# A change to a kernel

A Trainium2 kernel in raw Bass. Each change is traced through the code before it is run; then its result is given, and at the end why.

## The inputs

From the reference program:

~~~python
kernel_name = 'mk_gps_d2_gnn_r8_13fd0c'
~~~

The reference program's inputs, by name, type and shape:

~~~text
x: float32 [1250, 512]
src: int32 [21250]
dst: int32 [21250]
edge_attr_8: float32 [21250, 8]
L0_gnn_Wq: float32 [512, 512]
L0_gnn_bq: float32 [512]
L0_gnn_Wk: float32 [512, 512]
L0_gnn_bk: float32 [512]
L0_gnn_Wv: float32 [512, 512]
L0_gnn_bv: float32 [512]
L0_gnn_Wo: float32 [512, 512]
L0_gnn_bo: float32 [512]
L0_gnn_ln_att_g: float32 [512]
L0_gnn_ln_att_b: float32 [512]
L0_gnn_ln_ff_g: float32 [512]
L0_gnn_ln_ff_b: float32 [512]
L0_gnn_W1: float32 [1024, 512]
L0_gnn_b1: float32 [1024]
L0_gnn_W2: float32 [512, 1024]
L0_gnn_b2: float32 [512]
L0_mix_Wq: float32 [512, 512]
L0_mix_Wk: float32 [512, 512]
L0_mix_Wv: float32 [512, 512]
L0_mix_W1: float32 [512, 512]
L0_mix_W2: float32 [512, 512]
L0_ffn_W_f: float32 [1024, 512]
L0_ffn_b_f: float32 [512]
L0_ffn_W_i: float32 [1024, 512]
L0_ffn_b_i: float32 [512]
L0_ffn_W_c: float32 [1024, 512]
L0_ffn_b_c: float32 [512]
L0_ffn_W_o: float32 [1024, 512]
L0_ffn_b_o: float32 [512]
L1_gnn_W1: float32 [512, 256]
L1_gnn_b1: float32 [256]
L1_gnn_W2: float32 [256, 512]
L1_gnn_b2: float32 [512]
L1_mix_Wq: float32 [512, 512]
L1_mix_bq: float32 [512]
L1_mix_Wk: float32 [512, 512]
L1_mix_bk: float32 [512]
L1_mix_Wv: float32 [512, 512]
L1_mix_bv: float32 [512]
L1_mix_Wo: float32 [512, 512]
L1_mix_bo: float32 [512]
L1_ffn_Wr0: float32 [512, 4]
L1_ffn_W1_0: float32 [4, 512, 256]
L1_ffn_b1_0: float32 [4, 256]
L1_ffn_W2_0: float32 [4, 256, 512]
L1_ffn_b2_0: float32 [4, 512]
L1_ffn_Wr1: float32 [512, 8]
L1_ffn_W1_1: float32 [8, 512, 256]
L1_ffn_b1_1: float32 [8, 256]
L1_ffn_W2_1: float32 [8, 256, 512]
L1_ffn_b2_1: float32 [8, 512]
~~~

## The kernel

This version passes the check below. Parts that the changes do not touch are left out, as marked.

~~~python
from contextlib import ExitStack, contextmanager
import numpy as np
import concourse.bass as bass
from concourse import mybir
F32 = mybir.dt.float32
F16 = mybir.dt.float16
BF16 = mybir.dt.bfloat16
I32 = mybir.dt.int32
ALU = mybir.AluOpType
ACT = mybir.ActivationFunctionType
AX = mybir.AxisListType
RMAX = bass.bass_isa.ReduceOp.max
P = 128
# ... lines 14 to 16 left out
KC = C // P
# ... lines 18 to 20 left out
COLS = [(a, min(512, NP - a)) for a in range(0, NP, 512)]
H, D = 8, 64
# ... lines 23 to 25 left out
ST = (EP + RT * (P - 1)) // P
FIELDS = 3 + H
BIG = 1.0e38
# ... lines 29 to 36 left out
        self.chained = 0
        self.used = []
    @contextmanager
    def semaphore(self, name):
        handle = self.nc.alloc_semaphore(name=name)
        self.used.append(handle)
        yield handle
# ... lines 44 to 48 left out
    def link(self, eng, ins):
        self.chained += 1
        ins.then_inc(self.dve_chain, 1)
        eng.wait_ge(self.dve_chain, self.chained)
def feature_major(ap, k=KC):
    return ap.rearrange("p (k n) -> p k n", k=k)
def products(g, name, groups, evacuate, by="vector", loads=(), ring=4):
    nc = g.nc
    with ExitStack() as ctx:
# ... lines 58 to 61 left out
        block = ctx.enter_context(nc.Block())
# ... lines 63 to 72 left out
        def empty(eng):
            for n, terms in enumerate(groups):
                eng.wait_ge(summed, n + 1)
                rows, cols = terms[0][0].shape[-1], terms[0][1].shape[-1]
# ... lines 77 to 79 left out
            def _(dve):
                empty(dve)
        else:
            @block.scalar
            def _(act):
                empty(act)
        if loads:
            @block.sync
            def _(sp):
                for dst, src in loads:
                    sp.dma_start(dst, src).then_inc(loaded, 16)
                sp.wait_ge(loaded, 16 * len(loads))
# ... lines 92 to 95 left out
        def _(sp):
            for dst, src in pairs:
                sp.dma_start(dst, src).then_inc(moved, 16)
            sp.wait_ge(moved, 16 * len(pairs))
def on_vector(g, steps):
    with g.nc.Block(no_gpsimd_drain=True) as block:
        @block.vector
        def _(dve):
            for make in steps:
                g.link(dve, make(dve))
def on_scalar(g, name, steps):
    with g.nc.Block(no_gpsimd_drain=True) as block:
        @block.scalar
        def _(act):
            for make in steps:
                make(act)
def transposes(g, name, blocks, dst_of, dtype=F32, per_bank=4, by="vector"):
    nc = g.nc
    ident = g.ident if dtype == F32 else g.ident_bf
    m = blocks[0].shape[-1]
    batches = [blocks[i:i + per_bank] for i in range(0, len(blocks), per_bank)]
    with ExitStack() as ctx:
        banks = [ctx.enter_context(nc.psum_tensor(f"{name}_bank{i}", [P, per_bank, P], dtype)) for i in range(3)]
        turned = ctx.enter_context(g.semaphore(f"{name}_turned"))
        copied = ctx.enter_context(g.semaphore(f"{name}_copied"))
        block = ctx.enter_context(nc.Block(no_gpsimd_drain=True))
        @block.tensor
        def _(pe):
            for j, batch in enumerate(batches):
                if j >= 3:
                    pe.wait_ge(copied, j - 2)
                for i, src in enumerate(batch):
                    last = pe.transpose(banks[j % 3][0:m, i, :], src, ident[:, :])
                last.then_inc(turned, 1)
# ... lines 130 to 140 left out
            def _(dve):
                copy_out(dve)
        else:
            @block.scalar
            def _(act):
                copy_out(act)
# ... lines 147 to 169 left out
        def _(dve):
            dve.wait_ge(cut, 4)
            dve.tensor_copy(g.ident_bf[:, :], g.ident[:, :])
            dve.tensor_copy(g.numbers_f[:, :], g.numbers[:, :])
            dve.tensor_copy(g.place_f[:, :], g.place[:, :])
def layer_norm(g, name, src, dst, gain=None, shift=None, loads=(), sq=None):
    nc = g.nc
    with ExitStack() as ctx:
        mean = [ctx.enter_context(nc.psum_tensor(f"{name}_mean{c}", [P, 512], F32)) for c in range(len(COLS))]
        var = [ctx.enter_context(nc.psum_tensor(f"{name}_var{c}", [P, 512], F32)) for c in range(len(COLS))]
        if sq is None:
            sq = ctx.enter_context(nc.sbuf_tensor(f"{name}_sq", [P, KC, NP], F32))
# ... lines 182 to 191 left out
        block = ctx.enter_context(nc.Block())
# ... lines 193 to 237 left out
            def _(sp):
                for d, s in loads:
                    sp.dma_start(d, s).then_inc(loaded, 16)
                sp.wait_ge(loaded, 16 * len(loads))
# ... lines 242 to 246 left out
def where(n):
    m, c = divmod(n, len(COLS))
    return m, slice(COLS[c][0], COLS[c][0] + COLS[c][1])
def tables(g, name, x, weights, biases, outs, relu=False, loads=()):
# ... lines 251 to 253 left out
    with ExitStack() as ctx:
        bank = [ctx.enter_context(nc.psum_tensor(f"{name}_bank{i}", [P, 512], F32)) for i in range(4)]
# ... lines 256 to 258 left out
        stored = [ctx.enter_context(g.semaphore(f"{name}_stored{i}")) for i in range(4)]
        loaded = ctx.enter_context(g.semaphore(f"{name}_loaded"))
        block = ctx.enter_context(nc.Block())
        @block.tensor
        def _(pe):
            for n, (i, r) in enumerate(jobs):
                if n >= 4:
                    pe.wait_ge(emptied, n - 3)
                for k in range(KC):
                    mm = pe.matmul(bank[n % 4][:, 0:width], x[:, k, r * P:(r + 1) * P], weights[i][:, k, :],
                                   start=(k == 0), stop=(k == KC - 1))
                mm.then_inc(summed, 1)
# ... lines 271 to 292 left out
def sort_edges(g, src_d, dst_d, attr_d, src_by_tile_d, table, tile_node, edge, pos_i):
    nc = g.nc
    with ExitStack() as ctx:
        def sb(name, shape, dt=F32):
            return ctx.enter_context(nc.sbuf_tensor(name, shape, dt))
        src_i = sb("src_i", [P, ET], I32)
        part_i = sb("part_i", [P, 2, ET], I32)
        lo = sb("lo", [P, ET])
# ... lines 301 to 318 left out
        before = sb("before", [P, RT])
# ... lines 320 to 326 left out
        KT = 21
# ... lines 328 to 337 left out
            def _(sp):
                sp.dma_start(src_i[:, :], src_d).then_inc(edges_in, 16)
                sp.dma_start(dst_i[:, :], dst_d).then_inc(edges_in, 16)
                sp.dma_start(attr[:, :, :], attr_d).then_inc(edges_in, 16)
# ... lines 342 to 361 left out
            def _(pool):
                pool.memset(blank[:, :, 0:1], 255.0)
                pool.memset(blank[:, :, 1:2].bitcast(I32), NP - 1)
                pool.memset(blank[:, :, 2:], 0.0)
# ... lines 366 to 373 left out
            def _(sp):
                sp.dma_start(table.rearrange("(p t) f -> p (t f)", p=P),
                             blank[:, :, :].rearrange("p t f -> p (t f)")).then_inc(blanked, 16)
                load_keys(sp, 0)
                load_keys(sp, 1)
                sp.wait_ge(blanked, 16)
            @block.tensor
            def _(pe):
                for t in range(ET):
                    q = t % per_bank
                    mm = pe.matmul(bank[t // per_bank][:, q * RT:(q + 1) * RT], is_lo[:, t, :],
                                   is_hi_bf[:, t, :], start=True, stop=True)
                    if q == per_bank - 1 or t == ET - 1:
                        mm.then_inc(counted, 1)
# ... lines 388 to 398 left out
        with ExitStack() as inner:
            bank = inner.enter_context(nc.psum_tensor("node_bank", [P, 2, 512], F32))
            summed = inner.enter_context(g.semaphore("node_summed"))
            block = inner.enter_context(nc.Block(no_gpsimd_drain=True))
            @block.tensor
            def _(pe):
                pe.matmul(bank[:, 0, 0:RT], g.ones[:, :], total[:, :], start=True, stop=True)
                pe.matmul(bank[:, 1, 0:RT], g.below[:, :], total[:, :], start=True,
                          stop=True).then_inc(summed, 1)
# ... lines 408 to 444 left out
        with ExitStack() as inner:
            bank = [inner.enter_context(nc.psum_tensor(f"pick_bank{i}", [P, 512], F32)) for i in range(banks_n)]
            turn_bank = [bank[banks_n - 3 + i][:, :].bitcast(BF16).rearrange("p (a n) -> p a n", n=P) for i in range(3)]
# ... lines 448 to 467 left out
            def _(act):
                for j in range(turns_n):
                    n = min(per_turn, ET - j * per_turn)
                    act.wait_ge(lo_turned, j + 1)
                    act.activation(is_lo_t[:, j * per_turn:j * per_turn + n, :], turn_bank[j % 3][:, 0:n, :],
                                   ACT.Copy).then_inc(lo_copied, 1)
            @block.sync
            def _(sp):
                for i in range(2, len(chunks)):
                    sp.wait_ge(ranked, i - 1)
                    load_keys(sp, i)
# ... lines 479 to 503 left out
def scatter_and_tables(g, d, edge, pos_i, table, x, xn, z, sq, feat, rows, fold, wh, q_sb, outs, scale, h_scale):
    nc = g.nc
    NC = len(COLS)
    R = 3
# ... lines 508 to 512 left out
    GROUPS = T0 + 3 * RT
    AHEAD = 4
    SLOT = (2, 0, 1)
    with ExitStack() as s0:
        def sb(n, shape, dt=F32):
            return s0.enter_context(nc.sbuf_tensor(f"st_{n}", shape, dt))
        def sem(n):
            return s0.enter_context(g.semaphore(f"st_{n}"))
# ... lines 521 to 528 left out
        bank = [s0.enter_context(nc.psum_tensor(f"st_bank{i}", [P, 512], F32)) for i in range(2)] + mean[0:2]
# ... lines 530 to 535 left out
        stored = [sem(f"stored{i}") for i in range(R)]
# ... lines 537 to 542 left out
        block = s0.enter_context(nc.Block())
# ... lines 544 to 577 left out
        def _(pe):
# ... lines 579 to 593 left out
            def group(n):
# ... lines 595 to 605 left out
                elif n < V0:
                    m, cs = where(n - K0)
# ... lines 608 to 683 left out
        def _(act):
            def squares(layer, src):
                for c, (a, n) in enumerate(COLS):
                    act.wait_ge(s_centred, layer * NC + c + 1)
                    act.activation(sq[:, :, a:a + n], src[:, :, a:a + n], ACT.Square).then_inc(s_squared, 1)
            def roots(layer):
                for c, (a, n) in enumerate(COLS):
                    act.wait_ge(s_eps, layer * NC + c + 1)
                    act.activation(rstd[:, a:a + n], rstd[:, a:a + n], ACT.Sqrt).then_inc(s_root, 1)
            def mix(n):
# ... lines 694 to 696 left out
                elif n < V0:
                    m, cs = where(n - K0)
# ... lines 699 to 701 left out
                else:
                    to = fold[:, n - F0, :]
                act.activation(to, bank[n % 4][:, 0:to.shape[-1]], ACT.Copy).then_inc(mix_out, 1)
            squares(0, xn)
# ... lines 706 to 713 left out
            act.wait_ge(w_in, 16 * len(loads))
            act.wait_ge(s_scaled, 2 * NC)
            for k in range(KC):
                act.activation(z[:, k, :], z[:, k, :], ACT.Identity, scale=gain[:, k:k + 1],
                               bias=shift[:, k:k + 1]).then_inc(z_done, 1)
            for n in range(K0, T0):
                mix(n)
# ... lines 721 to 727 stand in the diff
    PARTS = 4
    PT = ST // PARTS
# ... lines 730 to 737 stand in the diff
            return s0.enter_context(nc.sbuf_tensor(f"sm_{n}", shape, dt))
        def sem(n):
            return s0.enter_context(g.semaphore(f"sm_{n}"))
        k_rows, spread = sb("k_rows", [P, R, C]), sb("spread", [P, 2, 4 * P])
        lo_turn = sb("lo_turn", [PT, PARTS, P], BF16)
        context = sb("context", [P, KC, C])
        small, kmax, ksum = sb("small", [P, 3, RT]), sb("kmax", [P, KC]), sb("ksum", [P, 2, KC])
        y = feature_major(v[:, :, :].rearrange("p k n -> p (k n)"))
        v_rows = v[:, :, :].rearrange("p k n -> p (k n)").rearrange("p (r c) -> p r c", r=RT)
        ring = [s0.enter_context(nc.psum_tensor(f"sm_ring{i}", [P, 512], F32)) for i in range(RING)]
        q_bank = [s0.enter_context(nc.psum_tensor(f"sm_q_bank{i}", [P, 512], F32)) for i in range(3)]
        lo_bank = s0.enter_context(nc.psum_tensor("sm_lo_bank", [P, 512], F32))
        passed, free, multiplied = sem("passed"), sem("free"), sem("multiplied")
        gathered = [sem(f"gathered{i}") for i in range(R)]
        tiled = [sem(f"tiled{i}") for i in range(PARTS)]
        split, turned, turn_out, marks, marked, expanded = (sem("split"), sem("turned"), sem("turn_out"),
# ... lines 754 to 766 stand in the diff
        def due(t):
            return min(GROUPS, max(0, (t - 12) * GROUPS // (ST - 16)))
        @block.gpsimd
        def _(pool):
            for t in range(ST):
                if t % PT == 0:
# ... lines 773 to 775 left out
                pool.indirect_dma_start(k_rows[:, t % R, :], None, k_table,
                                        bass.IndirectOffsetOnAxis(ap=dst[:, t:t + 1], axis=0)
                                        ).then_inc(gathered[t % R], 16)
        @block.sync
        def _(sp):
            for i in range(PARTS):
                ts = slice(i * PT, (i + 1) * PT)
                sp.dma_start(sorted_e[:, ts, :], by_tile[:, ts, :]).then_inc(tiled[i], 16)
            sp.wait_ge(split, PARTS)
            sp.dma_start(sorted_e[:, :, :].rearrange("p t f -> p (t f)"),
                         table.rearrange("(p t) f -> p (t f)", p=P)).then_inc(sorted_in, 16)
            for i in range(PARTS):
                ts = slice(i * PT, (i + 1) * PT)
                sp.wait_ge(free, (i + 1) * PT)
                sp.dma_start(s_table.rearrange("(t p) h -> p t h", p=P)[:, ts, :],
                             score[:, ts, :]).then_inc(score_out, 16)
# ... lines 792 to 794 left out
        def _(pe):
            def mix(n):
                if n >= RING:
                    pe.wait_ge(*emptied(n - RING))
                bank = ring[n % RING]
                if n < KT:
                    pe.wait_ge(q_scaled, n - QT + 1)
                    for k in range(KC):
                        mm = pe.transpose(bank[:, k * P:(k + 1) * P], rows[:, n - QT, k * P:(k + 1) * P], g.ident[:, :])
                elif n < C0:
                    pe.wait_ge(k_exp, KC + 1)
                    for k in range(KC):
                        mm = pe.transpose(bank[:, k * P:(k + 1) * P], feat[:, k, (n - KT) * P:(n - KT + 1) * P],
                                          g.ident[:, :])
                elif n < A0:
                    pe.wait_ge(kt_out, RT)
                    for r in range(RT):
# ... lines 812 to 824 stand in the diff
                pe.wait_ge(split, i + 1)
                if i >= 1:
                    pe.wait_ge(marked, i * PT // 4)
                pe.transpose(lo_bank[0:PT, 0:P], lo[:, i * PT:(i + 1) * PT], g.ident[:, :]).then_inc(turned, 1)
            def spread_lo(u):
                if u * 4 % PT == 0:
                    turn(u * 4 // PT)
                    pe.wait_ge(turn_out, u * 4 // PT + 1)
                elif u >= 1:
                    pe.wait_ge(marked, u)
                for t in range(4 * u, 4 * u + 4):
                    i, j = divmod(t, PT)
                    mm = pe.matmul(lo_bank[:, (t % 4) * P:(t % 4 + 1) * P],
                                   g.ident_bf[0:PT, j:j + 1].broadcast_to([PT, P]), lo_turn[:, i, :],
# ... lines 839 to 842 left out
            for t in range(ST):
# ... lines 844 to 849 left out
                pe.matmul(q_bank[t % 3][:, :], spread[:, t // 4 % 2, (t % 4) * P:(t % 4 + 1) * P],
                          q_sb[:, bass.ds(node * C, C)], start=True, stop=True).then_inc(expanded, 1)
# ... lines 852 to 858 left out
        def _(act):
# ... lines 860 to 883 left out
            for m in range(KC):
                act.wait_ge(k_max, m + 1)
                act.activation(feat[:, m, 0:N], feat[:, m, 0:N], ACT.Exp, bias=kmax[:, m:m + 1],
                               accum_out=ksum[:, 0, m:m + 1]).then_inc(k_exp, 1)
            act.wait_ge(q_inv, 1)
            for r in range(RT):
                act.activation(rows[:, r, :], rows[:, r, :], ACT.Copy, scale=small[:, 2, r:r + 1]).then_inc(q_scaled, 1)
            done = 0
            for t in range(ST):
                if t % 4 == 0 and t + 4 < ST and (t + 4) % PT == 0:
                    turn_out_of((t + 4) // PT)
                while done < min(A0, due(t)):
                    mix(done)
                    done += 1
            while done < A0:
# ... lines 899 to 901 left out
        def _(dve):
            def part(i):
                ts = slice(i * PT, (i + 1) * PT)
                dve.wait_ge(tiled[i], 16)
                dve.tensor_copy(lo[:, ts], sorted_e[:, ts, 0])
                dve.tensor_copy(dst[:, ts], sorted_e[:, ts, 2].bitcast(I32)).then_inc(split, 1)
            def mark(u):
                dve.wait_ge(marks, u + 1)
                if u >= 2:
                    dve.wait_ge(expanded, 4 * (u - 1))
# ... lines 912 to 931 stand in the diff
            for r in range(RT):
                dve.tensor_reduce(small[:, 0, r:r + 1], rows[:, r, :], AX.X, ALU.max, negate=True).then_inc(q_max, 1)
            for i in range(1, PARTS):
                part(i)
            mark(0)
            for m in range(KC):
                dve.tensor_reduce(kmax[:, m:m + 1], feat[:, m, 0:N], AX.X, ALU.max, negate=True).then_inc(k_max, 1)
            done = 0
            for t in range(ST):
# ... lines 941 to 945 left out
                dve.tensor_tensor(k_rows[:, i, :], q_bank[t % 3][:, :], k_rows[:, i, :],
                                  ALU.mult).then_inc(multiplied, 1)
                dve.wait_ge(multiplied, t + 1)
                dve.tensor_reduce(score[:, t, :], k_rows[:, i, :].rearrange("p (h d) -> p h d", h=H), AX.X,
                                  ALU.add).then_inc(free, 1)
                if t == 2:
                    dve.wait_ge(q_exp, RT)
                    g.link(dve, dve.reciprocal(small[:, 2, :], small[:, 1, :]))
                    dve.tensor_scalar(small[:, 2, :], small[:, 2, :], float(C) ** -0.5, None,
                                      ALU.mult).then_inc(q_inv, 1)
                if t == 8:
                    dve.wait_ge(k_exp, KC)
                    dve.reciprocal(ksum[:, 1, :], ksum[:, 0, :]).then_inc(k_inv, 1)
                    dve.memset(feat[:, :, N:], 0.0).then_inc(k_exp, 1)
                while done < due(t - 3):
                    mix(done)
                    done += 1
# ... lines 963 to 1075 stand in the diff
    ON_DVE = 5
    PARTS = 4
    PT = ST // PARTS
    W = C + H
    with ExitStack() as s0:
        def sb(n, shape, dt=F32):
            return s0.enter_context(nc.sbuf_tensor(f"at_{n}", shape, dt))
        def sem(n):
            return s0.enter_context(g.semaphore(f"at_{n}"))
        rows = sb("rows", [P, R, C])
        onehot, apart = sb("onehot", [P, R, P]), sb("apart", [P, R, P])
        minus_lo, one = sb("minus_lo", [P, ST]), sb("one", [P, 1])
        banks = [s0.enter_context(nc.psum_tensor(f"at_bank{i}", [P, 1024], F32)) for i in range(4)]
        passed, cleared, scaled, marked, squared = (sem("passed"), sem("cleared"), sem("scaled"), sem("marked"),
                                                    sem("squared"))
        summed, added = sem("summed"), sem("added")
        gathered = [sem(f"gathered{i}") for i in range(R)]
        loaded = sem("loaded")
        weighed = [sem(f"weighed{i}") for i in range(PARTS)]
        block = s0.enter_context(nc.Block())
        @block.sync
        def _(sp):
            for i in range(PARTS):
                ts = slice(i * PT, (i + 1) * PT)
                sp.dma_start(weight[:, ts, :],
                             p_table.rearrange("(t p) h -> p t h", p=P)[:, ts, :]).then_inc(weighed[i], 16)
            for dst, src in loads:
                sp.dma_start(dst, src).then_inc(loaded, 16)
            sp.wait_ge(loaded, 16 * len(loads))
        @block.gpsimd
        def _(pool):
            for t in range(ST):
                if t >= R:
                    wait_apart(pool, passed, summed, t - R + 1)
                pool.indirect_dma_start(rows[:, t % R, :], None, v_table,
                                        bass.IndirectOffsetOnAxis(ap=dst[:, t:t + 1], axis=0)
                                        ).then_inc(gathered[t % R], 16)
# ... lines 1113 to 1147 left out
            def add(t):
                node = dve.value_load(tile_node[0:1, t:t + 1], min_val=0, max_val=RT - 1)
                dve.wait_ge(summed, t + 1)
                if t >= 1:
                    dve.wait_ge(added, t)
                at = acc[:, bass.ds(node * W, W)]
                dve.tensor_tensor(at, at, banks[t % 4][:, 0:W], ALU.add).then_inc(added, 1)
# ... lines 1155 to 1172 left out
def kernel_body(nc, d, out):
    g = Ctx(nc)
    with ExitStack() as life:
        def sb(name, shape, dt=F32, scope=life):
            return scope.enter_context(nc.sbuf_tensor(name, shape, dt))
        def dram(name, shape, dt=F32):
            return nc.dram_tensor(name, shape, dt).ap()
        g.dve_chain = life.enter_context(nc.semaphore("dve_chain"))
        g.ident = sb("ident", [P, P])
# ... lines 1182 to 1191 left out
        tile_node = sb("tile_node", [1, ST], I32)
        lo_t = sb("lo_t", [P, ST])
        dst_t = sb("dst_t", [P, ST], I32)
        k_table = dram("k_table", (NP, C))
# ... lines 1196 to 1198 left out
        table = dram("edge_table", (ST * P, FIELDS))
        s_table = dram("s_table", (ST * P, H))
        p_table = dram("p_table", (ST * P, H))
# ... lines 1202 to 1206 left out
        with ExitStack() as s0:
# ... lines 1208 to 1212 left out
                def _(pool):
                    pool.iota(tile_i[:, :], pattern=[[1, ST]], base=0, channel_multiplier=0)
            on_vector(g, [lambda dve: dve.tensor_copy(g.tile_numbers[:, :], tile_i[:, :])])
            sort_edges(g, d["src"], d["dst"], d["attr"], d["src_by_tile"], table, tile_f, edge, pos_i)
            on_vector(g, [lambda dve: dve.tensor_copy(tile_node[:, :], tile_f[:, :])])
        x = sb("x", [P, KC, NP])
        xn = sb("xn", [P, KC, NP])
        g.end_phase()
        front = ExitStack()
        q_sb = sb("q_sb", [P, RT * C], scope=front)
        z, sq, feat = [sb(n, [P, KC, NP], scope=front) for n in ("z", "sq", "feat")]
        wh = sb("wh", [P, KC * GATES * C], scope=front)
        mix_rows = wh[:, 0:RT * C].rearrange("p (r c) -> p r c", r=RT)
        fold = wh[:, RT * C:RT * C + KC * C].rearrange("p (k n) -> p k n", k=KC)
        scatter_and_tables(g, d, edge, pos_i, table, x, xn, z, sq, feat, mix_rows, fold, wh, q_sb, [k_table, v_table],
                           scale, h_scale)
        g.end_phase()
# ... lines 1230 to 1239 stand in the diff
        w1 = sb("w1", [P, KC, HID], scope=att)
        wo_w2 = sb("wo_w2", [P, HID // P * C], scope=att)
        columns = sb("columns", [P, 24 + M16], scope=att)
        late = sb("late", [P, KC * GATES * C], scope=att)
        flat = lambda w: w[:, :, :].rearrange("p k n -> p (k n)")
        with ExitStack() as s0:
            weight = sb("weight_t", [P, ST, H], scope=s0)
            attend(g, lo_t, dst_t, tile_node, v_table, p_table, weight, agg,
# ... lines 1248 to 1252 left out
        rows_and_lstm(g, d, x, xn, agg, wo_w2[:, :], w1, columns, late,
# ... lines 1254 to 1256 left out
        layer_1(g, d, x, xn, lo_t, dst_t, tile_node, r_table, chosen_0, chosen_1, out)
W = 256
# ... lines 1259 to 1274 left out
def rows_and_lstm(g, d, x, h, acc, wo_w2, w1, columns, late, spare_rows, spare_column, scale, h_scale):
    nc = g.nc
    with ExitStack() as s0:
        def sb(name, shape, dt=F32):
            return s0.enter_context(nc.sbuf_tensor(name, shape, dt))
        def sem(name):
            return s0.enter_context(g.semaphore(f"l_{name}"))
# ... lines 1282 to 1297 left out
        turn = acc[:, 0:16 * 2 * SPREAD].rearrange("p (a q g e) -> p a q g e", a=2, q=2, g=GATES)
# ... lines 1299 to 1304 left out
        def scratch(c):
            room = xp[:, c % 2, :, :].rearrange("p m n -> p (m n)").rearrange("p (k n) -> p k n", n=W)
# ... lines 1307 to 1321 left out
        block = s0.enter_context(nc.Block(no_gpsimd_drain=True))
# ... lines 1323 to 1354 left out
        def _(pe):
# ... lines 1356 to 1397 left out
            def norm_step(c, i):
                hid, feat, sq = scratch(c)
# ... lines 1400 to 1409 left out
            def source(c, stage, second=False):
                hid, feat, sq = scratch(c)
# ... lines 1412 to 1428 left out
            def rows(par, q, k, first=False, signal=None):
# ... lines 1430 to 1503 left out
        def _(act):
            def rows_step(c, i):
                hid, feat, sq = scratch(c)
                cs = slice(c * W, (c + 1) * W)
# ... lines 1508 to 1593 left out
        def _(dve):
            def rows_step(c, i):
                hid, feat, sq = scratch(c)
                cs = slice(c * W, (c + 1) * W)
# ... lines 1598 to 1765 left out
def layer_1(g, d, x, xn, lo_t, dst_t, tile_node, r_table, chosen_0, chosen_1, out):
# ... lines 1767 to 1769 left out
    with ExitStack() as s0:
        def sb(name, shape, dt=F32, scope=s0):
            return scope.enter_context(nc.sbuf_tensor(name, shape, dt))
# ... lines 1773 to 1803 left out
        def add(dve, n, bank):
            m, cs = where(n)
            return dve.tensor_tensor(x[:, m, cs], bank, x[:, m, cs], ALU.add)
# ... lines 1807 to 1815 left out
        experts(g, 1, 8, xn, later, chosen_1, None, x=x, out=out)
def graph_and_attention(g, d, s0, x, xn, lo_t, dst_t, tile_node, r_table, w1, b1, r, acc, wq, wk, wv, bk, bv, bq, bo,
# ... lines 1818 to 1820 left out
    NC = len(COLS)
# ... lines 1822 to 1825 left out
    GROUPS = F0 + KC * NC
    def sb(n, shape, dt=F32):
        return s0.enter_context(nc.sbuf_tensor(f"ga_{n}", shape, dt))
    def sem(n):
        return s0.enter_context(g.semaphore(f"ga_{n}"))
    rows = sb("rows", [P, SLOTS, W])
# ... lines 1832 to 1835 left out
    ring = [s0.enter_context(nc.psum_tensor(f"ga_ring{i}", [P, 512], F32)) for i in range(4)]
    r_summed, r_ready, r_stored = sem("r_summed"), sem("r_ready"), sem("r_stored")
    r_added = sem("r_added")
    passed, ready, summed, added = sem("passed"), sem("ready"), sem("summed"), sem("added")
    gathered = [sem(f"gathered{i}") for i in range(SLOTS)]
    cleared, product, q_out, taken = sem("cleared"), sem("product"), sem("q_out"), sem("taken")
    q_exp, q_done, k_biased, k_exp, k_done = sem("q_exp"), sem("q_done"), sem("k_biased"), sem("k_exp"), sem("k_done")
    inv_eps, inv_done, o_done = sem("inv_eps"), sem("inv_done"), sem("o_done")
    x_added, wo_in = sem("x_added"), sem("wo_in")
    block = s0.enter_context(nc.Block())
# ... lines 1846 to 1860 left out
    def _(pool):
        wait_apart(pool, passed, cleared, 1)
        wait_apart(pool, passed, r_stored, 16 * RT)
        for t in range(ST):
            if t >= SLOTS:
                wait_apart(pool, passed, summed, t - SLOTS + 1)
            pool.indirect_dma_start(rows[:, t % SLOTS, 0:256], None, r_table,
                                    bass.IndirectOffsetOnAxis(ap=dst_t[:, t:t + 1], axis=0)
                                    ).then_inc(gathered[t % SLOTS], 16)
    @block.sync
    def _(sp):
        for i in range(RT):
            sp.wait_ge(r_ready, i + 1)
            sp.dma_start(r_table[i * P:(i + 1) * P, :], r[:, i, :]).then_inc(r_stored, 16)
        sp.wait_ge(product, K0)
        sp.dma_start(wo[:, :, :].rearrange("p k n -> p (k n)"), d["a_Wo"]).then_inc(wo_in, 16)
        sp.wait_ge(r_stored, 16 * RT)
        sp.wait_ge(wo_in, 16)
# ... lines 1879 to 1970 left out
        def add(t):
            node = dve.value_load(tile_node[0:1, t:t + 1], min_val=0, max_val=RT - 1)
            dve.wait_ge(summed, t + 1)
            if t >= 1:
                dve.wait_ge(added, t)
            at = acc[:, bass.ds(node * W, W)]
            dve.tensor_tensor(at, at, tile_bank[t % 4][:, 0:W], ALU.add).then_inc(added, 1)
# ... lines 1978 to 2049 left out
    def sb(name, shape):
        return scope.enter_context(g.nc.sbuf_tensor(f"e{level}_{name}", shape, F32))
# ... lines 2052 to 2060 left out
def experts(g, level, n_e, src, tiles, chosen_d, dst, next_loads=(), x=None, out=None):
# ... lines 2062 to 2065 left out
        def sb(name, shape, dt=F32):
            return s0.enter_context(nc.sbuf_tensor(f"e{level}_{name}", shape, dt))
        prob, mask = sb("prob", [P, RT, n_e]), sb("mask", [P, RT, n_e])
        left, eq, prio = sb("left", [P, RT, n_e]), sb("eq", [P, RT, n_e]), sb("prio", [P, n_e])
        one = sb("one", [P, RT])
# ... lines 2071 to 2080 left out
        own_sem = {n: s0.enter_context(g.semaphore(f"e{level}_{n}")) for n in ("shifted", "raised", "own_in", "b2_summed")}
        with nc.psum_tensor(f"e{level}_b2_bank", [P, 512], F32) as b2_bank, nc.Block(no_gpsimd_drain=True) as choosing:
            @choosing.tensor
            def _(pe):
                pe.wait_ge(own_sem["own_in"], 1)
                pe.matmul(b2_bank[0:K, :], g.ident[0:n_e, 0:K], b2[:, :], start=True, stop=False)
                for e in range(n_e):
                    for f in range(F):
                        mm = pe.matmul(b2_bank[0:K, :], own_b1[:, e, f, :], w2[:, e, f, :], start=False,
                                       stop=(e == n_e - 1 and f == F - 1))
                mm.then_inc(own_sem["b2_summed"], 1)
            @choosing.scalar
            def _(act):
                act.wait_ge(own_sem["shifted"], 1)
                act.activation(prob[:, :, :], prob[:, :, :], ACT.Exp).then_inc(own_sem["raised"], 1)
                act.wait_ge(own_sem["b2_summed"], 1)
                act.activation(b2_rest[:, :], b2_bank[0:K, :], ACT.Copy)
# ... lines 2098 to 2114 left out
                                  ALU.subtract).then_inc(own_sem["shifted"], 1)
# ... lines 2116 to 2135 left out
        sem = {n: s0.enter_context(g.semaphore(f"e{level}_{n}")) for n in
               ("turned", "shares_in", "sent", "hidden", "relu", "weighed", "summed", "stored",
                "next", "out")}
        chosen_in = [[s0.enter_context(g.semaphore(f"e{level}_chosen{i}{j}")) for j in range(n_e // 2)]
                     for i in range(2)]
        block = s0.enter_context(nc.Block(no_gpsimd_drain=True))
# ... lines 2142 to 2148 left out
                    sp.wait_ge(sem["weighed"], (c - 1) * n_e)
# ... lines 2150 to 2158 left out
                    sp.wait_ge(sem["stored"], c + 1)
# ... lines 2160 to 2178 left out
                    pe.wait_ge(sem["stored"], c)
# ... lines 2180 to 2185 left out
                pe.wait_ge(sem["weighed"], n + 1)
# ... lines 2187 to 2194 left out
                mm.then_inc(sem["turned"], 1)
# ... lines 2196 to 2203 left out
                act.wait_ge(sem["turned"], i + 1)
# ... lines 2205 to 2210 left out
                    act.wait_ge(sem["weighed"], n - 1)
# ... lines 2212 to 2225 left out
                                  ALU.mult).then_inc(sem["weighed"], 1)
# ... lines 2227 to 2233 left out
                    ins.then_inc(sem["stored"], 1)
# ... lines 2235 to 2249 left out
    src = np.full(EP, NP - 1, np.int32)
    src[:E] = a["src"]
    dst = np.zeros(EP, np.int32)
# ... lines 2253 to 2295 left out
~~~

## The check

Each version is built for the chip and then run in the instruction-level simulator with its race detector on. The run must end, and the outputs must be finite and agree with the reference within bounds. A version can fail by a data race, a semaphore race, a deadlock, NaN or inf, wrong values, a read of memory that it has not written, or a refusal by the build. The simulator fills memory that was never written with NaN and refuses most reads of bytes that still belong to an earlier tile.

## Change 1, to the kernel above

~~~diff
--- before.py
+++ after.py
@@ -721,7 +721,7 @@
 def wait_apart(eng, passed, sem, value):
     eng.wait_ge(sem, value)
     eng.sem_inc(passed, 1)
-def scores_and_mix(g, table, s_table, sorted_e, lo, dst, tile_node, k_table, q_sb, score, x, xn, rows, feat, v, fold, qt):
+def scores_and_mix(g, table, s_table, sorted_e, lo, dst, tile_node, k_table, q_sb, score, xn, rows, feat, v, qt):
     nc = g.nc
     NC = len(COLS)
     R = 4
@@ -730,8 +730,7 @@
     QT, KT = 0, RT
     C0 = KT + RT
     A0 = C0 + KC
-    G0 = A0 + KC * NC
-    GROUPS = G0 + KC * NC
+    GROUPS = A0 + KC * NC
     RING = 4
     with ExitStack() as s0:
         def sb(n, shape, dt=F32):
@@ -754,13 +753,13 @@
                                                             sem("marks"), sem("marked"), sem("expanded"))
         sorted_in, score_out = sem("sorted_in"), sem("score_out")
         product, cleared = sem("product"), sem("cleared")
-        qt_out, kt_out, c_out, y_out, x_out = [sem(n) for n in ("qt_out", "kt_out", "c_out", "y_out", "x_out")]
+        qt_out, kt_out, c_out, y_out = [sem(n) for n in ("qt_out", "kt_out", "c_out", "y_out")]
         q_max, q_exp, q_inv, q_scaled = sem("q_max"), sem("q_exp"), sem("q_inv"), sem("q_scaled")
-        k_max, k_exp, k_inv, x_y = sem("k_max"), sem("k_exp"), sem("k_inv"), sem("x_y")
+        k_max, k_exp, k_inv = sem("k_max"), sem("k_exp"), sem("k_inv")
         block = s0.enter_context(nc.Block())
         by_tile = table.rearrange("(t p) f -> p t f", p=P)
-        first = [QT, KT, C0, A0, G0, GROUPS]
-        outs = [qt_out, kt_out, c_out, y_out, x_out]
+        first = [QT, KT, C0, A0]
+        outs = [qt_out, kt_out, c_out, y_out]
         def emptied(n):
             s = max(i for i in range(len(outs)) if first[i] <= n)
             return outs[s], n - first[s] + 1
@@ -812,13 +811,10 @@
                         mm = pe.matmul(bank[:, :], rows[:, r, (n - C0) * P:(n - C0 + 1) * P], v_rows[:, r, :],
                                        start=(r == 0), stop=(r == RT - 1))
                 else:
-                    m, cs = where(n - A0 if n < G0 else n - G0)
+                    m, cs = where(n - A0)
                     pe.wait_ge(c_out, KC)
-                    if n >= G0:
-                        pe.wait_ge(y_out, KC * NC)
-                    w, src = (context, qt) if n < G0 else (fold, y)
                     for k in range(KC):
-                        mm = pe.matmul(bank[:, 0:cs.stop - cs.start], w[:, k, m * P:(m + 1) * P], src[:, k, cs],
+                        mm = pe.matmul(bank[:, 0:cs.stop - cs.start], context[:, k, m * P:(m + 1) * P], qt[:, k, cs],
                                        start=(k == 0), stop=(k == KC - 1))
                 mm.then_inc(product, 1)
             def turn(i):
@@ -912,20 +908,11 @@
                 dve.tensor_scalar(spread[:, u % 2, :], lo_bank[:, :], g.place_f[:, 0:1], None,
                                   ALU.is_equal).then_inc(marked, 1)
             def mix(n):
-                if A0 <= n < G0:
+                if n >= A0:
                     m, cs = where(n - A0)
                     dve.wait_ge(product, n + 1)
                     dve.tensor_tensor(y[:, m, cs], ring[n % RING][:, 0:cs.stop - cs.start], xn[:, m, cs],
                                       ALU.add).then_inc(y_out, 1)
-                elif n >= G0:
-                    m, cs = where(n - G0)
-                    if n == G0:
-                        dve.wait_ge(y_out, KC * NC)
-                    dve.tensor_tensor(x[:, m, cs], x[:, m, cs], y[:, m, cs], ALU.add).then_inc(x_y, 1)
-                    dve.wait_ge(product, n + 1)
-                    dve.wait_ge(x_y, n - G0 + 1)
-                    dve.tensor_tensor(x[:, m, cs], ring[n % RING][:, 0:cs.stop - cs.start], x[:, m, cs],
-                                      ALU.add).then_inc(x_out, 1)
             dve.memset(small[:, 1, :], 0.0)
             dve.memset(ksum[:, 0, :], 0.0).then_inc(cleared, 1)
             part(0)
@@ -963,113 +950,131 @@
             while done < GROUPS:
                 mix(done)
                 done += 1
-def running_max(g, tag, score, start, peak, openness):
+def softmax_and_mix(g, sorted_e, score, table, s_table, p_table, room, x, y, fold):
     nc = g.nc
-    back = tag == "back"
-    turn = (lambda ap: ap[:, ::-1]) if back else (lambda ap: ap)
-    with ExitStack() as ctx:
-        def sb(name, shape):
-            return ctx.enter_context(nc.sbuf_tensor(f"{tag}_{name}", shape, F32))
-        penalty = sb("penalty", [P, H, ST])
-        ends = sb("ends", [P, 2, H])
-        ends_t = sb("ends_t", [H, 2, P])
-        state = sb("state", [H, P])
-        carry_t = sb("carry_t", [H, P])
-        carry = sb("carry", [P, H])
-        on_vector(g, [
-            lambda dve: dve.tensor_copy(penalty[:, :, :], start[:, :].unsqueeze(1).broadcast_to([P, H, ST])),
-            lambda dve: dve.memset(penalty[:, :, 0:1], -BIG),
-            lambda dve: dve.tensor_tensor_scan(peak[:, :, :].rearrange("p h t -> p (h t)"),
-                                               penalty[:, :, :].rearrange("p h t -> p (h t)"),
-                                               score[:, :, :].rearrange("p h t -> p (h t)"),
-                                               0.0, ALU.add, ALU.max),
-            lambda dve: dve.tensor_tensor_scan(openness[:, :], start[:, :], start[:, :], 0.0, ALU.min, ALU.min),
-            lambda dve: dve.tensor_copy(ends[:, 0, :], peak[:, :, ST - 1]),
-            lambda dve: dve.tensor_copy(ends[:, 1, :], openness[:, ST - 1:ST].broadcast_to([P, H])),
-        ])
-        transposes(g, f"{tag}_ends", [ends[:, 0, :], ends[:, 1, :]], lambda j, n: ends_t[:, :, :])
-        shifted = turn(carry_t[:, :])
-        on_vector(g, [
-            lambda dve: dve.tensor_tensor_scan(state[:, :], turn(ends_t[:, 1, :]), turn(ends_t[:, 0, :]),
-                                               -BIG, ALU.add, ALU.max),
-            lambda dve: dve.memset(carry_t[:, :], -BIG),
-            lambda dve: dve.tensor_copy(shifted[:, 1:P], state[:, 0:P - 1]),
-        ])
-        with nc.psum_tensor(f"{tag}_carry_bank", [P, H], F32) as bank, \
-                g.semaphore(f"{tag}_carry_turned") as turned, nc.Block(no_gpsimd_drain=True) as block:
-            @block.tensor
-            def _(pe):
-                pe.transpose(bank[:, :], carry_t[:, :], g.ident[0:H, 0:H]).then_inc(turned, 1)
-            @block.vector
-            def _(dve):
-                dve.wait_ge(turned, 1)
-                g.link(dve, dve.tensor_copy(carry[:, :], bank[:, :]))
-                g.link(dve, dve.tensor_tensor(penalty[:, :, :],
-                                              openness[:, :].unsqueeze(1).broadcast_to([P, H, ST]),
-                                              carry[:, :].unsqueeze(2).broadcast_to([P, H, ST]), ALU.add))
-                dve.tensor_tensor(peak[:, :, :], peak[:, :, :], penalty[:, :, :], ALU.max)
-def segment_softmax_weights(g, sorted_e, score, table, s_table, p_table, room):
-    nc = g.nc
-    with ExitStack() as ctx:
-        def sb(name, shape, dt=F32):
-            return ctx.enter_context(nc.sbuf_tensor(name, shape, dt))
-        key = sb("key", [P, ST + 2])
-        edge_key_i = sb("edge_key_i", [P, 2], I32)
-        start_f = sb("start_f", [P, ST])
-        start_b = sb("start_b", [P, ST])
-        open_f = sb("open_f", [P, ST])
-        open_b = sb("open_b", [P, ST])
+    NC = len(COLS)
+    GROUPS, RING = KC * NC, 6
+    with ExitStack() as s0:
+        def sb(n, shape, dt=F32):
+            return s0.enter_context(nc.sbuf_tensor(f"sx_{n}", shape, dt))
+        def sem(n):
+            return s0.enter_context(g.semaphore(f"sx_{n}"))
+        key, edge_key_i = sb("key", [P, ST + 2]), sb("edge_key_i", [P, 2], I32)
+        start, opened = sb("start", [P, 2, ST]), sb("opened", [P, 2, ST])
         s_f = sb("s_f", [P, H, ST])
         s_b, peak_f, peak_b = [
             room[:, :, :].rearrange("p k n -> p (k n)")[:, i * H * ST:(i + 1) * H * ST].rearrange("p (h t) -> p h t", h=H)
             for i in range(3)]
-        weight = sb("weight", [P, ST, H])
-        rows = table.rearrange("(p t) f -> p t f", p=P)
-        with g.semaphore("key_cleared") as cleared, g.semaphore("keys_in") as keys_in, nc.Block() as block:
-            @block.vector
-            def _(dve):
-                dve.memset(edge_key_i[:, :], -1).then_inc(cleared, 1)
-            @block.sync
-            def _(sp):
-                sp.wait_ge(cleared, 1)
-                sp.dma_start(edge_key_i[1:P, 0:1].bitcast(F32), rows[0:P - 1, ST - 1, 1:2],
-                             allow_slow_non_contiguous=True).then_inc(keys_in, 16)
-                sp.dma_start(edge_key_i[0:P - 1, 1:2].bitcast(F32), rows[1:P, 0, 1:2],
-                             allow_slow_non_contiguous=True).then_inc(keys_in, 16)
-                sp.dma_start(score[:, :, :].rearrange("p t h -> p (t h)"),
-                             s_table.rearrange("(p t) h -> p (t h)", p=P)).then_inc(keys_in, 16)
-                sp.wait_ge(keys_in, 48)
-        on_vector(g, [
-            lambda dve: dve.tensor_copy(key[:, 1:ST + 1], sorted_e[:, :, 1].bitcast(I32)),
-            lambda dve: dve.tensor_copy(key[:, 0:1], edge_key_i[:, 0:1]),
-            lambda dve: dve.tensor_copy(key[:, ST + 1:ST + 2], edge_key_i[:, 1:2]),
-            lambda dve: dve.tensor_tensor(start_f[:, :], key[:, 1:ST + 1], key[:, 0:ST], ALU.not_equal),
-            lambda dve: dve.tensor_tensor(start_b[:, ::-1], key[:, 1:ST + 1], key[:, 2:ST + 2], ALU.not_equal),
-            lambda dve: dve.tensor_scalar(start_f[:, :], start_f[:, :], -BIG, None, ALU.mult),
-            lambda dve: dve.tensor_scalar(start_b[:, :], start_b[:, :], -BIG, None, ALU.mult),
-            lambda dve: dve.scalar_tensor_tensor(s_f[:, :, :], score[:, :, :].rearrange("p t h -> p h t"),
-                                                 float(D) ** -0.5,
-                                                 sorted_e[:, :, 3:3 + H].rearrange("p t h -> p h t"),
-                                                 ALU.mult, ALU.add),
-            lambda dve: dve.tensor_copy(s_b[:, :, ::-1], s_f[:, :, :]),
-        ])
-        running_max(g, "forth", s_f, start_f, peak_f, open_f)
-        running_max(g, "back", s_b, start_b, peak_b, open_b)
-        on_vector(g, [
-            lambda dve: dve.tensor_tensor(peak_f[:, :, :], peak_f[:, :, :], peak_b[:, :, ::-1], ALU.max),
-            lambda dve: dve.tensor_tensor(s_f[:, :, :], s_f[:, :, :], peak_f[:, :, :], ALU.subtract),
-        ])
-        with g.semaphore("weighed") as weighed, g.semaphore("weights_out") as out, nc.Block() as block:
-            @block.scalar
-            def _(act):
-                act.activation(weight[:, :, :].rearrange("p t h -> p h t"), s_f[:, :, :],
-                               ACT.Exp).then_inc(weighed, 1)
-            @block.sync
-            def _(sp):
-                sp.wait_ge(weighed, 1)
-                sp.dma_start(p_table.rearrange("(p t) h -> p (t h)", p=P),
-                             weight[:, :, :].rearrange("p t h -> p (t h)")).then_inc(out, 16)
-                sp.wait_ge(out, 16)
+        penalty = sb("penalty", [P, 2, H, ST])
+        ends, carry = sb("ends", [P, 2, 2, H]), sb("carry", [P, 2, H])
+        ends_t, state, carry_t = sb("ends_t", [H, 2, 2 * P]), sb("state", [H, 2, P]), sb("carry_t", [H, 2, P])
+        weight = penalty[:, 0, :, :].rearrange("p h t -> p (h t)").rearrange("p (t h) -> p t h", h=H)
+        ring = [s0.enter_context(nc.psum_tensor(f"sx_ring{i}", [P, 512], F32)) for i in range(RING)]
+        ends_bank = s0.enter_context(nc.psum_tensor("sx_ends_bank", [P, 512], F32))
+        carry_bank = s0.enter_context(nc.psum_tensor("sx_carry_bank", [P, 512], F32))
+        cleared, keys_in, ended, turned, shifted, carried = (sem("cleared"), sem("keys_in"), sem("ended"), sem("turned"),
+                                                            sem("shifted"), sem("carried"))
+        product, added, risen, weighed, stored, x_y = (sem("product"), sem("added"), sem("risen"), sem("weighed"),
+                                                       sem("stored"), sem("x_y"))
+        by_lane = table.rearrange("(p t) f -> p t f", p=P)
+        score_h, bias_h = score[:, :, :].rearrange("p t h -> p h t"), sorted_e[:, :, 3:3 + H].rearrange("p t h -> p h t")
+        block = s0.enter_context(nc.Block(no_gpsimd_drain=True))
+        @block.sync
+        def _(sp):
+            sp.wait_ge(cleared, 1)
+            sp.dma_start(score[:, :, :].rearrange("p t h -> p (t h)"),
+                         s_table.rearrange("(p t) h -> p (t h)", p=P)).then_inc(keys_in, 16)
+            sp.dma_start(edge_key_i[1:P, 0:1].bitcast(F32), by_lane[0:P - 1, ST - 1, 1:2],
+                         allow_slow_non_contiguous=True).then_inc(keys_in, 16)
+            sp.dma_start(edge_key_i[0:P - 1, 1:2].bitcast(F32), by_lane[1:P, 0, 1:2],
+                         allow_slow_non_contiguous=True).then_inc(keys_in, 16)
+            sp.wait_ge(weighed, 1)
+            sp.dma_start(p_table.rearrange("(p t) h -> p (t h)", p=P),
+                         weight[:, :, :].rearrange("p t h -> p (t h)")).then_inc(stored, 16)
+            sp.wait_ge(stored, 16)
+        @block.tensor
+        def _(pe):
+            def group(n):
+                m, cs = where(n)
+                if n >= RING:
+                    pe.wait_ge(added, n - RING + 1)
+                for k in range(KC):
+                    mm = pe.matmul(ring[n % RING][:, 0:cs.stop - cs.start], fold[:, k, m * P:(m + 1) * P], y[:, k, cs],
+                                   start=(k == 0), stop=(k == KC - 1))
+                mm.then_inc(product, 1)
+            for n in range(RING):
+                group(n)
+            for i in range(2):
+                pe.wait_ge(ended, i + 1)
+                for j in range(2):
+                    mm = pe.transpose(ends_bank[0:H, (2 * i + j) * P:(2 * i + j + 1) * P], ends[:, i, j, :], g.ident[:, :])
+                mm.then_inc(turned, 1)
+            for i in range(2):
+                pe.wait_ge(shifted, i + 1)
+                pe.transpose(carry_bank[:, i * H:(i + 1) * H], carry_t[:, i, :], g.ident[0:H, 0:H]).then_inc(carried, 1)
+            for n in range(RING, GROUPS):
+                group(n)
+        @block.scalar
+        def _(act):
+            act.wait_ge(risen, 1)
+            act.activation(weight[:, :, :].rearrange("p t h -> p h t"), s_f[:, :, :], ACT.Exp).then_inc(weighed, 1)
+        @block.vector
+        def _(dve):
+            def scan_lane(i, values, peak):
+                one = start[:, i, :]
+                dve.tensor_copy(penalty[:, i, :, :], one.unsqueeze(1).broadcast_to([P, H, ST])).then_inc(g.dve_chain, 1)
+                g.chained += 1
+                dve.wait_ge(g.dve_chain, g.chained)
+                g.link(dve, dve.memset(penalty[:, i, :, 0:1], -BIG))
+                g.link(dve, dve.tensor_tensor_scan(peak[:, :, :].rearrange("p h t -> p (h t)"),
+                                                   penalty[:, i, :, :].rearrange("p h t -> p (h t)"),
+                                                   values[:, :, :].rearrange("p h t -> p (h t)"), 0.0, ALU.add, ALU.max))
+                g.link(dve, dve.tensor_tensor_scan(opened[:, i, :], one, one, 0.0, ALU.min, ALU.min))
+                g.link(dve, dve.tensor_copy(ends[:, i, 0, :], peak[:, :, ST - 1]))
+                dve.tensor_copy(ends[:, i, 1, :], opened[:, i, ST - 1:ST].broadcast_to([P, H])).then_inc(ended, 1)
+            def scan_lanes(i):
+                turn = (lambda ap: ap[:, ::-1]) if i else (lambda ap: ap)
+                dve.wait_ge(turned, i + 1)
+                g.link(dve, dve.tensor_copy(ends_t[:, i, :], ends_bank[0:H, i * 2 * P:(i + 1) * 2 * P]))
+                g.link(dve, dve.tensor_tensor_scan(state[:, i, :], turn(ends_t[:, i, P:2 * P]), turn(ends_t[:, i, 0:P]),
+                                                   -BIG, ALU.add, ALU.max))
+                g.link(dve, dve.memset(carry_t[:, i, :], -BIG))
+                dve.tensor_copy(turn(carry_t[:, i, :])[:, 1:P], state[:, i, 0:P - 1]).then_inc(shifted, 1)
+            def carry_on(i, peak):
+                dve.wait_ge(carried, i + 1)
+                g.link(dve, dve.tensor_copy(carry[:, i, :], carry_bank[:, i * H:(i + 1) * H]))
+                g.link(dve, dve.tensor_tensor(penalty[:, i, :, :], opened[:, i, :].unsqueeze(1).broadcast_to([P, H, ST]),
+                                              carry[:, i, :].unsqueeze(2).broadcast_to([P, H, ST]), ALU.add))
+                g.link(dve, dve.tensor_tensor(peak[:, :, :], peak[:, :, :], penalty[:, i, :, :], ALU.max))
+            def add(n):
+                m, cs = where(n)
+                dve.wait_ge(product, n + 1)
+                dve.tensor_tensor(x[:, m, cs], ring[n % RING][:, 0:cs.stop - cs.start], x[:, m, cs],
+                                  ALU.add).then_inc(added, 1)
+            dve.memset(edge_key_i[:, :], -1).then_inc(cleared, 1)
+            dve.tensor_tensor(x[:, :, :], x[:, :, :], y[:, :, :], ALU.add).then_inc(x_y, 1)
+            dve.tensor_copy(key[:, 1:ST + 1], sorted_e[:, :, 1].bitcast(I32))
+            dve.wait_ge(keys_in, 48)
+            dve.tensor_copy(key[:, 0:1], edge_key_i[:, 0:1])
+            g.link(dve, dve.tensor_copy(key[:, ST + 1:ST + 2], edge_key_i[:, 1:2]))
+            dve.tensor_tensor(start[:, 0, :], key[:, 1:ST + 1], key[:, 0:ST], ALU.not_equal)
+            g.link(dve, dve.tensor_tensor(start[:, 1, ::-1], key[:, 1:ST + 1], key[:, 2:ST + 2], ALU.not_equal))
+            g.link(dve, dve.tensor_scalar(start[:, :, :], start[:, :, :], -BIG, None, ALU.mult))
+            g.link(dve, dve.scalar_tensor_tensor(s_f[:, :, :], score_h, float(D) ** -0.5, bias_h, ALU.mult, ALU.add))
+            scan_lane(0, s_f, peak_f)
+            g.link(dve, dve.tensor_copy(s_b[:, :, ::-1], s_f[:, :, :]))
+            scan_lane(1, s_b, peak_b)
+            scan_lanes(0)
+            dve.wait_ge(x_y, 1)
+            add(0)
+            scan_lanes(1)
+            add(1)
+            carry_on(0, peak_f)
+            carry_on(1, peak_b)
+            g.link(dve, dve.tensor_tensor(peak_f[:, :, :], peak_f[:, :, :], peak_b[:, :, ::-1], ALU.max))
+            dve.tensor_tensor(s_f[:, :, :], s_f[:, :, :], peak_f[:, :, :], ALU.subtract).then_inc(risen, 1)
+            for n in range(2, GROUPS):
+                add(n)
 def attend(g, lo, dst, tile_node, v_table, p_table, weight, acc, loads):
     nc = g.nc
     R = 4
@@ -1230,10 +1235,10 @@
         with ExitStack() as s0:
             sorted_e = sb("sorted_e", [P, ST, FIELDS], scope=s0)
             score = sb("score", [P, ST, H], scope=s0)
-            scores_and_mix(g, table, s_table, sorted_e, lo_t, dst_t, tile_node, k_table, q_sb, score, x, xn,
-                           mix_rows, feat, sq, fold, z)
+            scores_and_mix(g, table, s_table, sorted_e, lo_t, dst_t, tile_node, k_table, q_sb, score, xn,
+                           mix_rows, feat, sq, z)
             g.end_phase()
-            segment_softmax_weights(g, sorted_e, score, table, s_table, p_table, feat)
+            softmax_and_mix(g, sorted_e, score, table, s_table, p_table, feat, x, sq, fold)
         front.close()
         att = ExitStack()
         agg = sb("agg", [P, RT * (C + H)], scope=att)
~~~

### Trace

1. The diff in order.
- `scores_and_mix`: parameters `x` and `fold` go, and `qt` stays. `GROUPS` becomes `A0 + KC * NC`; semaphores `x_out` and `x_y` go; `first` and `outs` have four entries; PE and DVE lose the `n >= G0` groups.
- `running_max` and `segment_softmax_weights` go. `softmax_and_mix` enters: one Block, `ring` of 6 banks, `ends_bank`, `carry_bank`, 12 semaphores, `penalty [P,2,H,ST]`, `ends_t [H,2,256]`, and `weight` aliasing `penalty[:,0]`.
- The caller passes `x, sq, fold` to the new function.

2. `scores_and_mix`: does `emptied` still name the right count? For n = A0, `max(i ...)` gives 3, so it returns `y_out, 1`. For n = A0-1 it gives `c_out, KC`. DVE's `mix(n)` does nothing below A0 and then increments `y_out` once per group. ACT is still bounded by `min(A0, due(t))`. The last DVE loop reaches GROUPS. The counts agree, and no reader of `x_out` or `x_y` remains in the printed lines.

3. Who writes `y` before `fold @ y`? `y` was a view of `v`, which is `sq`. All its groups are finished inside the previous Block, whose end precedes the new one together with `g.end_phase()`. PE reading `y` beside DVE reading `y` in `x += y` is read against read. The rooms for `s_b` and the peaks are in `feat`, whose last use was in the previous Block.

4. Loads. `cleared` reaches 1 after the memset of `edge_key_i`, then three DMAs of 16 each give `keys_in` 48, which is the total of all three. The copies into `key[:,0:1]` and `key[:,ST+1]` come after that. `score` is overwritten only after `s_table` is stored in the earlier Block. `key[:,1:ST+1]` was issued earlier on DVE, and the link after the last key copy covers it, since the Trainium skill gives VectorE a strict FIFO queue.

5. DVE chain. The two `start` writes are disjoint halves, and the second is linked before the `-BIG` scaling. In `scan_lane`, the penalty copy increments `dve_chain`, `g.chained` rises by one and the wait uses that value, the same as a link. Memset, scan, `opened` and the first `ends` write are each linked. The second `ends` write increments `ended`. `s_b` is linked before lane 1. Reversal is applied to both scan inputs and to the `carry_t` output as in the removed version, so the values agree.

6. `x`. `x_y` is waited on before `add(0)`. Each `add(n)` waits for `product` n+1. PE's group 6 waits for `added` 1, and `add(0)` depends only on group 0. Before that, PE waits for `ended` 1 and 2 and `shifted` 1 and 2. DVE's `scan_lanes(1)` waits for `turned` 2, which needs `ended` 2, already issued. `carry_on(1)` needs `carried` 2, which needs `shifted` 2. No cycle appears. Each reused ring bank is released by its own add: group 6 uses bank 0 after add 0, and group 7 uses bank 1 after add 1.

7. Bank count: 6 + 1 + 1 = 8, each [P,512] fp32, 2 KiB. That fills PSUM exactly. Space in SBUF grows by about 2 KiB for `ends_t`, `state` and `carry_t`, while two H*ST arrays replace the old penalty and weight. No sum is needed.

8. `weight` aliases `penalty[:,0]`. Its last reader is the max in `carry_on(0)`, linked and before `risen`. ACT writes after `risen` 1, and SP stores after `weighed` 1. This closes.

9. `ends_bank` by hand. PE for i=0 waits for `ended` 1, writes columns 0:256 on partitions 0:8, and raises `turned` to 1. For i=1 it waits only for `ended` 2, then writes columns 256:512 of the same bank and partitions. DVE issues `scan_lane(0)` (ended 1), the `s_b` copy, `scan_lane(1)` (ended 2), then `scan_lanes(0)`: `dve.wait_ge(turned, 1)` and `dve.tensor_copy(ends_t[:, 0, :], ends_bank[0:H, 0:256])`. Is anything placed between that read and PE's i=1 transposes? PE would have to wait for the read to finish, but its only wait, `ended` 2, is raised before the read is issued. DVE would have to wait for `turned` 2, but waits for 1. Nothing orders them.

10. Do disjoint columns save it? The Trainium skill's PSUM page says two engines in one bank × 32-partition quadrant collide, disjoint columns included, and that guarding must be by bank. Columns 0:256 and 256:512 of fp32 are one 2 KiB bank, and partitions 0:8 are one quadrant. The timing is close as well: both the PE transposes and the DVE copy are released by the completion of the same `ends` copy.

11. `carry_bank` has the same form. PE's i=1 transpose is released by `shifted` 2, raised at the end of `scan_lanes(1)`. DVE then does `add(1)` and reads `carry_bank[:, 0:H]` after only `carried` 1. PE writes columns 8:16 of the same bank with no order against that read. `add(1)` merely makes overlap less likely.

12. Ranking. Data values, semaphore counts, aliasing and deadlock all close. The unordered PE write and DVE read of `ends_bank` remain, met right after the second lane scan, with `carry_bank` as a second instance. The columns are disjoint, so values would not differ by plain overwriting. The forecast is a report of a PSUM bank conflict at `ends_bank`.

Verdict before the run: it fails with a data race (chance of passing: 13 in 100).

### Result

The version failed with a data race.

~~~text
PsumBankConflict: PSUM bank conflict (core 0): DVE READ(sx_ends_bank) and the earlier PE WRITE(sx_ends_bank) both use PSUM bank 6, partitions 0-31, and nothing orders them: the earlier instruction is PE instruction #1367 and engine DVE is only synchronized with PE instructions through #1365.
Prior Instruction I-8772 :  PE Matmult out=[dt.float32@sx_ends_bank_set+384:[[512, 8], [1, 128]]] in=[dt.float32@ident_set:[[128, 128], [1, 128]], dt.float32@sx_ends_set+24:[[32, 128], [1, 8]]] start_tensor_calc=True stop_tensor_calc=True is_transpose=True tile_size=(128, 32) tile_position=(0, 0)  update:S[sx_turned]++1
Current Instruction I-8852 : DVE TensorCopy wait:S[sx_turned]>=1 out=[dt.float32@sx_ends_t_set:[[512, 8], [1, 256]]] in=[dt.float32@sx_ends_bank_set:[[512, 8], [1, 256]]]  update:S[dve_chain]++1
~~~

## Trying a fix

Step 9 found this fault: in the message, PE #1367 is lane 1's second transpose (column 384), while DVE's `turned` 1 covers PE only through #1365, lane 0's last. The read must wait for both lanes' transposes; step 11's `carry_bank` needs the same.

~~~diff
--- before.py
+++ after.py
@@ -1035,5 +1035,5 @@
             def scan_lanes(i):
                 turn = (lambda ap: ap[:, ::-1]) if i else (lambda ap: ap)
-                dve.wait_ge(turned, i + 1)
+                dve.wait_ge(turned, 2)
                 g.link(dve, dve.tensor_copy(ends_t[:, i, :], ends_bank[0:H, i * 2 * P:(i + 1) * 2 * P]))
                 g.link(dve, dve.tensor_tensor_scan(state[:, i, :], turn(ends_t[:, i, P:2 * P]), turn(ends_t[:, i, 0:P]),
@@ -1042,5 +1042,5 @@
                 dve.tensor_copy(turn(carry_t[:, i, :])[:, 1:P], state[:, i, 0:P - 1]).then_inc(shifted, 1)
             def carry_on(i, peak):
-                dve.wait_ge(carried, i + 1)
+                dve.wait_ge(carried, 2)
                 g.link(dve, dve.tensor_copy(carry[:, i, :], carry_bank[:, i * H:(i + 1) * H]))
                 g.link(dve, dve.tensor_tensor(penalty[:, i, :, :], opened[:, i, :].unsqueeze(1).broadcast_to([P, H, ST]),
~~~

Counts of 2 put every PE write of `ends_bank` and `carry_bank` before DVE's first read. No cycle arises: both `ended` increments precede `scan_lanes(0)`, and both `shifted` increments precede `carry_on(0)`; the adds between need only groups 0 and 1, issued before the transposes. Space and semaphore totals stay the same. The remaining risk is a later fault that the stopped run did not reach, but the ring banks and the `weight` alias close, so a pass is likely. Chance of passing: 88 in 100.

The patched version passed the check.

The pass confirms that the reported pair is now ordered; the patched version was not run on a chip. Waiting for `turned` 2 cures the fault. The overlap that it removes, of lane 0's copy with lane 1's transposes, is the one that the bank rule forbids. The try's "must wait for both lanes' transposes" is too strict: PE's lane 1 transposes could instead wait for lane 0's read. The `carried` hunk mends a fault visible in the code, but no run tested it alone, so its need is not proven by the result.

## Why change 1 failed

The Trainium skill's PSUM page forbids two engines in one bank × quadrant at once, whichever columns they use, so they must be ordered, by a wait or by the end of a block. Before the change, "forth" and "back" ran as separate `running_max` calls, each with its own blocks and carry bank, so one direction's read was over before the other's write.

A run on the chip can be harmed. If the accesses overlap, that page says the run ends with `PSUM_COLLISION`, status 1004, and colliding reads return wrong data. How often they would overlap here is not run.

The trace in hindsight. The forecast was right. Step 9 decided it by comparing `turned` 1 with `ended` 2, and step 10 supplied the bank and quadrant rule.

One timing remark in step 10 is loose: "both the PE transposes and the DVE copy are released by the completion of the same `ends` copy". PE's lane 1 transposes wait for `ended` 2; the DVE copy's wait is `turned` 1, and it merely stands later on DVE's queue, behind that `ends` copy.

Step 11's `carry_bank` fault is real in the code but unreported, so its consequence is not run. The patched version orders it too, by waiting for `carried` 2. Step 3 leans on `g.end_phase()`, whose body is left out. The result names no other pair, and the pass of the patched version supports the closures of steps 2 to 8.

To carry over. When several stages share one PSUM bank, check every two accesses to the same bank and quadrant by different engines among PE, ACT and DVE, reads and writes alike and whatever the columns. Each such pair must be ordered, by waits on either side or by the end of a block; it is not enough that each access comes after its own input.
